# Attention stage: causal masking of the transposed scores moved from TensorE mask matmuls before the exp to GpSimd selects on the probabilities

A Trainium2 kernel in raw Bass, reviewed for correctness before it was run.

## The reference

~~~python
import numpy as np
import jax
import jax.numpy as jnp
def _softmax(x, axis=-1):
    return jax.nn.softmax(x, axis=axis)
def _gelu(x):
    return jax.nn.gelu(x, approximate=True)
def _silu(x):
    return jax.nn.silu(x)
def _sigmoid(x):
    return jax.nn.sigmoid(x)
def _layernorm(x, axis=-1, eps=1e-05):
    m = jnp.mean(x, axis=axis, keepdims=True)
    v = jnp.var(x, axis=axis, keepdims=True)
    return (x - m) / jnp.sqrt(v + eps)
def _scatter_add(tgt, idx, src, axis=0):
    return tgt.at[idx].add(src)
def _segment_sum(src, seg, n):
    return jax.ops.segment_sum(src, seg, n)
kernel_name = 'mk_adaln_d2_jaxref_r4_c640fb'
def setup_inputs(seed: int=0):
    np.random.seed(seed)
    _w = jnp.asarray
    def _L0_attn_setup():
        import jax, jax.numpy as jnp
        import numpy as np
        B, L, H, I, K, G = (2, 1024, 256, 512, 4, 8)
        EPS = 1e-05
        def _layernorm(x, g, b):
            m = x.mean(-1, keepdims=True)
            v = jnp.var(x, axis=-1, keepdims=True)
            return (x - m) * jax.lax.rsqrt(v + EPS) * g + b
        key = jax.random.key(seed)
        ks = jax.random.split(key, 8)
        s = 0.02
        return {'hidden_states': jax.random.normal(ks[0], (B, L, H), jnp.float32), 'in_proj_w': jax.random.normal(ks[1], (2 * I, H), jnp.float32) * s, 'conv_w': jax.random.normal(ks[2], (I, I // G, K), jnp.float32) * s, 'conv_b': jax.random.normal(ks[3], (I,), jnp.float32) * s, 'ln_g': jnp.ones((I,), jnp.float32), 'ln_b': jnp.zeros((I,), jnp.float32), 'fc_w': jax.random.normal(ks[4], (H, I), jnp.float32) * s, 'fc_b': jnp.zeros((H,), jnp.float32), 'cproj_w': jax.random.normal(ks[5], (I, H), jnp.float32) * s, 'cproj_b': jnp.zeros((I,), jnp.float32), 'out_w': jax.random.normal(ks[6], (H, I), jnp.float32) * s}
    _L0_attn_in = _L0_attn_setup()
    def _L0_ffn_setup():
        import jax, jax.numpy as jnp
        import numpy as np
        from jax import lax
        T, B, I, M, O = (64, 64, 256, 256, 256)
        def _xavier(key, shape):
            fan_out, fan_in = shape
            limit = float(np.sqrt(6.0 / (fan_in + fan_out)))
            return jax.random.uniform(key, shape, jnp.float32, -limit, limit)
        key = jax.random.key(seed)
        ks = jax.random.split(key, 9)
        x = jax.random.normal(ks[0], (T, B, I), jnp.float32)
        return {'x': x, 'wf': _xavier(ks[1], (M, I)), 'uf': _xavier(ks[2], (M, M)), 'bf': jnp.zeros((M,), jnp.float32), 'wi': _xavier(ks[3], (M, I)), 'ui': _xavier(ks[4], (M, M)), 'bi': jnp.zeros((M,), jnp.float32), 'wc': _xavier(ks[5], (M, I)), 'uc': _xavier(ks[6], (M, M)), 'bc': jnp.zeros((M,), jnp.float32), 'wo': _xavier(ks[7], (O, I)), 'uo': _xavier(ks[8], (O, M)), 'bo': jnp.zeros((O,), jnp.float32), 'in_c': jnp.zeros((M,), jnp.float32)}
    _L0_ffn_in = _L0_ffn_setup()
    _L0_c = _w((lambda *s: np.random.randn(*s).astype(np.float32) * 0.05)(16, 256))
    _L0_wmod = _w((lambda *s: np.random.randn(*s).astype(np.float32) * 0.05)(256, 6 * 256) * 256 ** (-0.5))
    def _L1_attn_setup():
        import jax, jax.numpy as jnp
        import numpy as np
        import math
        B, T, C, H = (2, 512, 256, 16)
        HD = C // H
        SCALE = 1.0 / math.sqrt(HD)
        def _e8_head_dirs(n_heads: int) -> np.ndarray:
            roots = []
            for i in range(8):
                for j in range(i + 1, 8):
                    for si in (-1.0, 1.0):
                        for sj in (-1.0, 1.0):
                            r = np.zeros(8, dtype=np.float32)
                            r[i] = si
                            r[j] = sj
                            roots.append(r)
            roots = np.stack(roots)
            roots = roots / np.linalg.norm(roots, axis=1, keepdims=True)
            return roots[:n_heads]
        key = jax.random.key(seed)
        k1, k2, k3, k4 = jax.random.split(key, 4)
        x = jax.random.normal(k1, (B, T, C), dtype=jnp.float32)
        w_qkv = jax.random.normal(k2, (C, 3 * C), dtype=jnp.float32) * (1.0 / math.sqrt(C))
        w_out = jax.random.normal(k3, (C, C), dtype=jnp.float32) * (1.0 / math.sqrt(C))
        head_scales = jax.random.normal(k4, (H,), dtype=jnp.float32) * 0.1
        head_dirs = jnp.asarray(_e8_head_dirs(H))
        return {'x': x, 'w_qkv': w_qkv, 'w_out': w_out, 'head_scales': head_scales, 'head_dirs': head_dirs}
    _L1_attn_in = _L1_attn_setup()
    def _L1_ffn_setup():
        import jax, jax.numpy as jnp
        import numpy as np
        B, S, H = (4, 512, 256)
        E = 8
        GS = 2
        NG = E // GS
        F = int(H * 4 * (2.0 / 3.0))
        key = jax.random.key(seed)
        ks = jax.random.split(key, 7)
        sc_h = 1.0 / np.sqrt(H)
        sc_f = 1.0 / np.sqrt(F)
        return {'x': jax.random.normal(ks[0], (B, S, H), dtype=jnp.float32), 'Wr': jax.random.normal(ks[1], (H, E), dtype=jnp.float32) * sc_h, 'br': jnp.zeros((E,), dtype=jnp.float32), 'W_up': jax.random.normal(ks[2], (NG, H, F), dtype=jnp.float32) * sc_h, 'b_up': jax.random.normal(ks[3], (NG, F), dtype=jnp.float32) * 0.01, 'W_down': jax.random.normal(ks[4], (E, F, H), dtype=jnp.float32) * sc_f, 'b_down': jax.random.normal(ks[5], (E, H), dtype=jnp.float32) * 0.01}
    _L1_ffn_in = _L1_ffn_setup()
    _L1_c = _w((lambda *s: np.random.randn(*s).astype(np.float32) * 0.05)(16, 256))
    _L1_wmod = _w((lambda *s: np.random.randn(*s).astype(np.float32) * 0.05)(256, 6 * 256) * 256 ** (-0.5))
    _d = {'L0_attn_hidden_states': _L0_attn_in['hidden_states'], 'L0_attn_in_proj_w': _L0_attn_in['in_proj_w'], 'L0_attn_conv_w': _L0_attn_in['conv_w'], 'L0_attn_conv_b': _L0_attn_in['conv_b'], 'L0_attn_ln_g': _L0_attn_in['ln_g'], 'L0_attn_ln_b': _L0_attn_in['ln_b'], 'L0_attn_fc_w': _L0_attn_in['fc_w'], 'L0_attn_fc_b': _L0_attn_in['fc_b'], 'L0_attn_cproj_w': _L0_attn_in['cproj_w'], 'L0_attn_cproj_b': _L0_attn_in['cproj_b'], 'L0_attn_out_w': _L0_attn_in['out_w'], 'L0_ffn_wf': _L0_ffn_in['wf'], 'L0_ffn_uf': _L0_ffn_in['uf'], 'L0_ffn_bf': _L0_ffn_in['bf'], 'L0_ffn_wi': _L0_ffn_in['wi'], 'L0_ffn_ui': _L0_ffn_in['ui'], 'L0_ffn_bi': _L0_ffn_in['bi'], 'L0_ffn_wc': _L0_ffn_in['wc'], 'L0_ffn_uc': _L0_ffn_in['uc'], 'L0_ffn_bc': _L0_ffn_in['bc'], 'L0_ffn_wo': _L0_ffn_in['wo'], 'L0_ffn_uo': _L0_ffn_in['uo'], 'L0_ffn_bo': _L0_ffn_in['bo'], 'L0_ffn_in_c': _L0_ffn_in['in_c'], 'L0_c': _L0_c, 'L0_wmod': _L0_wmod, 'L1_attn_w_qkv': _L1_attn_in['w_qkv'], 'L1_attn_w_out': _L1_attn_in['w_out'], 'L1_attn_head_scales': _L1_attn_in['head_scales'], 'L1_attn_head_dirs': _L1_attn_in['head_dirs'], 'L1_ffn_Wr': _L1_ffn_in['Wr'], 'L1_ffn_br': _L1_ffn_in['br'], 'L1_ffn_W_up': _L1_ffn_in['W_up'], 'L1_ffn_b_up': _L1_ffn_in['b_up'], 'L1_ffn_W_down': _L1_ffn_in['W_down'], 'L1_ffn_b_down': _L1_ffn_in['b_down'], 'L1_c': _L1_c, 'L1_wmod': _L1_wmod}
    _x0 = _d['L0_attn_hidden_states']
    _d['L0_attn_hidden_states'] = jax.random.normal(jax.random.fold_in(jax.random.key(seed), 1), (16, 512, 256), dtype=_x0.dtype)
    del _x0
    return _d
def reference(L0_attn_hidden_states, L0_attn_in_proj_w, L0_attn_conv_w, L0_attn_conv_b, L0_attn_ln_g, L0_attn_ln_b, L0_attn_fc_w, L0_attn_fc_b, L0_attn_cproj_w, L0_attn_cproj_b, L0_attn_out_w, L0_ffn_wf, L0_ffn_uf, L0_ffn_bf, L0_ffn_wi, L0_ffn_ui, L0_ffn_bi, L0_ffn_wc, L0_ffn_uc, L0_ffn_bc, L0_ffn_wo, L0_ffn_uo, L0_ffn_bo, L0_ffn_in_c, L0_c, L0_wmod, L1_attn_w_qkv, L1_attn_w_out, L1_attn_head_scales, L1_attn_head_dirs, L1_ffn_Wr, L1_ffn_br, L1_ffn_W_up, L1_ffn_b_up, L1_ffn_W_down, L1_ffn_b_down, L1_c, L1_wmod):
    def _L0_attn_ref(hidden_states, in_proj_w, conv_w, conv_b, ln_g, ln_b, fc_w, fc_b, cproj_w, cproj_b, out_w):
        import jax, jax.numpy as jnp
        import numpy as np
        B, L, H, I, K, G = (2, 1024, 256, 512, 4, 8)
        EPS = 1e-05
        def _layernorm(x, g, b):
            m = x.mean(-1, keepdims=True)
            v = jnp.var(x, axis=-1, keepdims=True)
            return (x - m) * jax.lax.rsqrt(v + EPS) * g + b
        p = hidden_states @ in_proj_w.T
        h, gate = (p[..., :I], p[..., I:])
        gate = jax.nn.silu(gate)
        hc = jnp.transpose(h, (0, 2, 1))
        conv = jax.lax.conv_general_dilated(hc, conv_w, window_strides=(1,), padding=[(K - 1, 0)], feature_group_count=G, dimension_numbers=('NCH', 'OIH', 'NCH'))
        conv = conv + conv_b[None, :, None]
        h = jnp.transpose(conv, (0, 2, 1)) * gate
        residual = h
        hn = _layernorm(h, ln_g, ln_b)
        m = jax.nn.silu(hn @ fc_w.T + fc_b) @ cproj_w.T + cproj_b
        h = m + residual
        return h @ out_w.T
    def _L0_ffn_ref(x, wf, uf, bf, wi, ui, bi, wc, uc, bc, wo, uo, bo, in_c):
        import jax, jax.numpy as jnp
        import numpy as np
        from jax import lax
        T, B, I, M, O = (64, 64, 256, 256, 256)
        def _xavier(key, shape):
            fan_out, fan_in = shape
            limit = float(np.sqrt(6.0 / (fan_in + fan_out)))
            return jax.random.uniform(key, shape, jnp.float32, -limit, limit)
        batch = x.shape[1]
        c0 = jnp.broadcast_to(in_c, (batch, in_c.shape[0]))
        def step(c, xt):
            ft = jax.nn.sigmoid(xt @ wf.T + c @ uf.T + bf)
            it = jax.nn.sigmoid(xt @ wi.T + c @ ui.T + bi)
            gt = jnp.tanh(xt @ wc.T + c @ uc.T + bc)
            c = ft * c + it * gt
            return (c, None)
        c_final, _ = lax.scan(step, c0, x)
        h = jnp.tanh(jnp.einsum('tbi,oi->tbo', x, wo) + c_final @ uo.T + bo)
        return h
    def _L1_attn_ref(x, w_qkv, w_out, head_scales, head_dirs):
        import jax, jax.numpy as jnp
        import numpy as np
        import math
        B, T, C, H = (2, 512, 256, 16)
        HD = C // H
        SCALE = 1.0 / math.sqrt(HD)
        def _e8_head_dirs(n_heads: int) -> np.ndarray:
            roots = []
            for i in range(8):
                for j in range(i + 1, 8):
                    for si in (-1.0, 1.0):
                        for sj in (-1.0, 1.0):
                            r = np.zeros(8, dtype=np.float32)
                            r[i] = si
                            r[j] = sj
                            roots.append(r)
            roots = np.stack(roots)
            roots = roots / np.linalg.norm(roots, axis=1, keepdims=True)
            return roots[:n_heads]
        Bx, Tx, Cx = x.shape
        qkv = (x @ w_qkv).reshape(Bx, Tx, 3, H, HD)
        qkv = jnp.transpose(qkv, (2, 0, 3, 1, 4))
        q, k, v = (qkv[0], qkv[1], qkv[2])
        scores = jnp.einsum('bhqd,bhkd->bhqk', q, k) * SCALE
        causal = jnp.tril(jnp.ones((Tx, Tx), dtype=bool))
        scores = jnp.where(causal[None, None], scores, -jnp.inf)
        q_proj = jnp.einsum('bhtd,hd->bht', q[..., :8], head_dirs)
        k_proj = jnp.einsum('bhtd,hd->bht', k[..., :8], head_dirs)
        geo_bias = q_proj[..., :, None] * k_proj[..., None, :]
        scores = scores + head_scales[None, :, None, None] * geo_bias
        attn = jax.nn.softmax(scores, axis=-1)
        out = jnp.einsum('bhqk,bhkd->bhqd', attn, v)
        out = jnp.transpose(out, (0, 2, 1, 3)).reshape(Bx, Tx, Cx)
        return out @ w_out
    def _L1_ffn_ref(x, Wr, br, W_up, b_up, W_down, b_down):
        import jax, jax.numpy as jnp
        import numpy as np
        B, S, H = (4, 512, 256)
        E = 8
        GS = 2
        NG = E // GS
        F = int(H * 4 * (2.0 / 3.0))
        b, s, h = x.shape
        n_tok = b * s
        k = n_tok // E
        xf = x.reshape(n_tok, h)
        logits = xf @ Wr + br
        Sm = jax.nn.softmax(logits, axis=-1)
        G_t, idx_t = jax.lax.top_k(Sm.T, k)
        G = G_t.T
        idx = idx_t.T
        tokens = xf[idx]
        group = jnp.arange(E) // GS
        Wu = W_up[group]
        bu = b_up[group]
        mid = jax.nn.silu(jnp.einsum('keh,ehf->kef', tokens, Wu) + bu)
        out = jnp.einsum('kef,efh->keh', mid, W_down) + b_down
        y = jnp.zeros_like(xf).at[idx].add(G[..., None] * out)
        return y.reshape(b, s, h)
    x = L0_attn_hidden_states
    mod = (_silu(L0_c) @ L0_wmod).reshape(L0_c.shape[0], 6, 1, -1)
    sa, ca, ga, sb, cb, gb = (mod[:, 0], mod[:, 1], mod[:, 2], mod[:, 3], mod[:, 4], mod[:, 5])
    ga = (2 * (ga >= 0) - 1) * jnp.maximum(jnp.abs(ga), 0.25)
    gb = (2 * (gb >= 0) - 1) * jnp.maximum(jnp.abs(gb), 0.25)
    h = _layernorm(x, axis=-1) * (1 + ca) + sa
    x = x + ga * _L0_attn_ref(h, L0_attn_in_proj_w, L0_attn_conv_w, L0_attn_conv_b, L0_attn_ln_g, L0_attn_ln_b, L0_attn_fc_w, L0_attn_fc_b, L0_attn_cproj_w, L0_attn_cproj_b, L0_attn_out_w)
    h = _layernorm(x, axis=-1) * (1 + cb) + sb
    x = x + gb * _L0_ffn_ref(h, L0_ffn_wf, L0_ffn_uf, L0_ffn_bf, L0_ffn_wi, L0_ffn_ui, L0_ffn_bi, L0_ffn_wc, L0_ffn_uc, L0_ffn_bc, L0_ffn_wo, L0_ffn_uo, L0_ffn_bo, L0_ffn_in_c)
    mod = (_silu(L1_c) @ L1_wmod).reshape(L1_c.shape[0], 6, 1, -1)
    sa, ca, ga, sb, cb, gb = (mod[:, 0], mod[:, 1], mod[:, 2], mod[:, 3], mod[:, 4], mod[:, 5])
    ga = (2 * (ga >= 0) - 1) * jnp.maximum(jnp.abs(ga), 0.25)
    gb = (2 * (gb >= 0) - 1) * jnp.maximum(jnp.abs(gb), 0.25)
    h = _layernorm(x, axis=-1) * (1 + ca) + sa
    x = x + ga * _L1_attn_ref(h, L1_attn_w_qkv, L1_attn_w_out, L1_attn_head_scales, L1_attn_head_dirs)
    h = _layernorm(x, axis=-1) * (1 + cb) + sb
    x = x + gb * _L1_ffn_ref(h, L1_ffn_Wr, L1_ffn_br, L1_ffn_W_up, L1_ffn_b_up, L1_ffn_W_down, L1_ffn_b_down)
    return x
_drawn_inputs = setup_inputs
def setup_inputs(seed=0):
    import zlib
    import numpy as np
    out = dict(_drawn_inputs(seed))
    spreads = {'L0_attn_ln_g': (1.0, 0.6),
     'L0_attn_ln_b': (0.0, 0.8),
     'L0_attn_fc_b': (0.0, 0.8),
     'L0_attn_cproj_b': (0.0, 0.6),
     'L0_ffn_bf': (0.0, 0.8),
     'L0_ffn_bi': (0.0, 0.8),
     'L0_ffn_bc': (0.0, 0.564),
     'L0_ffn_bo': (0.0, 1.845),
     'L0_ffn_in_c': (0.0, 0.8),
     'L1_ffn_br': (0.0, 2.0)}
    factors = {'L0_attn_in_proj_w': 5.836,
     'L0_attn_conv_w': 5.895,
     'L0_attn_conv_b': 8.0,
     'L0_attn_fc_w': 5.948,
     'L0_attn_cproj_w': 5.727,
     'L0_attn_out_w': 3.456,
     'L0_ffn_uf': 4.352,
     'L0_ffn_ui': 3.627,
     'L1_attn_head_scales': 8.0,
     'L1_attn_head_dirs': 8.0,
     'L1_ffn_b_up': 64.0,
     'L1_ffn_b_down': 64.0,
     'L1_ffn_Wr': 3.02,
     'L1_ffn_W_up': 3.042,
     'L1_ffn_W_down': 2.845}
    for name, (base, spread) in spreads.items():
        noise = np.random.default_rng([zlib.crc32(name.encode()), seed]).standard_normal(out[name].shape)
        drawn = base * np.exp(spread * noise) if base else spread * noise
        out[name] = jnp.asarray(drawn.astype(out[name].dtype))
    for name, factor in factors.items():
        out[name] = (out[name] * factor).astype(out[name].dtype)
    return out
~~~

## The kernel before

This version passed the check below.

Parts that the change does not touch are left out, as marked.

~~~python
from contextlib import ExitStack
import numpy as np
import concourse.bass as bass
from concourse import mybir
F32 = mybir.dt.float32
F32R = mybir.dt.float32r
BF16 = mybir.dt.bfloat16
I32 = mybir.dt.int32
U32 = mybir.dt.uint32
ALU = mybir.AluOpType
ACT = mybir.ActivationFunctionType
AX = mybir.AxisListType
P = 128
NB = 16
T = 512
TT = T // P
D = 256
DK = D // P
NT = NB * TT
INNER = 512
IK = INNER // P
TAPS = 4
EPS = 1e-5
BANK = 512
SHIFT_A, SCALE_A, GATE_A, SHIFT_B, SCALE_B, GATE_B = 0, 2, 4, 6, 8, 10
class Signal:
    def __init__(self, ctx, nc, name, per=1, before=0):
        self.sem = ctx.enter_context(nc.semaphore(name))
# ... lines 29 to 35 left out
def program(nc, t, out):
    with ExitStack() as outer:
        def keep(name, shape, dt=F32):
            return outer.enter_context(nc.sbuf_tensor(name, shape, dt))
        ps = outer.enter_context(nc.psum_tensor("psum", [P, 8, BANK], F32))
# ... lines 41 to 60 left out
def finish_modulation(dve, table, sign, ready, scaled, signed, scales, gates):
# ... lines 62 to 64 left out
    for n, j in enumerate(gates):
        gate = table[:, j:j + 2, :]
        dve.tensor_scalar(sign[:, n], gate, 0.0, 2.0, ALU.is_ge, ALU.mult).then_inc(signed, 1)
        dve.wait_ge(signed, 4 * n + 1)
        dve.tensor_scalar(sign[:, n], sign[:, n], -1.0, None, ALU.add).then_inc(signed, 1)
# ... lines 70 to 73 left out
def mixer_stage(nc, t, ps, mem):
    x, ident, mod = mem["x"], mem["ident"], mem["mod0"]
    with ExitStack() as ctx:
        def sb(name, shape, dt=F32):
            return ctx.enter_context(nc.sbuf_tensor(name, shape, dt))
# ... lines 79 to 113 left out
        (GATE0, OUTT, CONV, LNT, MEAN, FC, VQ, VB, OUT, H0) = (0, 4, 6, 10, 12, 13, 15, 16, 17, 19)
        def bank(slot):
            return ps[:, slot % 8, :]
        pads, x_rest = signal("pads"), signal("x_loaded")
# ... lines 118 to 128 left out
        EARLY = 4
# ... lines 130 to 141 left out
        MOD_BANK, SUM_BANK, COMB_BANK = 7, 4, 5
        MOD_A = 4
        def sem(name):
            return ctx.enter_context(nc.semaphore("mw_" + name))
# ... lines 146 to 150 left out
        IN_H, IN_GATE = slice(0, INNER), slice(INNER, 2 * INNER)
        PIECES = ((f_in[:, :, IN_H], [w[:, :, IN_H] for w in w_in]), (f_in[:, :, IN_GATE], [w[:, :, IN_GATE] for w in w_in]),
                  (f_conv, [w[:, :, :] for w in w_conv]), (f_out, [w[:, :, :] for w in w_out]),
                  (f_fcg, [w[:, :, :] for w in w_fc]), (f_comb, [w[:, :, :] for w in w_comb]))
        H_W, GATE_W, CONV_W, OUT_W, FC_W, COMB_W = range(6)
# ... lines 156 to 436 left out
        def _(dve):
# ... lines 438 to 467 left out
            dve.wait_ge(*xs(NB - 1, 2))
        def pool_rstd(pool, i):
            pool.wait_ge(*s_eps(i, 1))
            pool.tensor_tensor(rstd[:, :], var_eps[:, :], mem["neg_half"][:, :], ALU.pow).then_inc(s_pow.sem, 1)
# ... lines 472 to 567 left out
def recurrent_stage(nc, t, ps, mem):
    x, ident, mod = mem["x"], mem["ident"], mem["mod0"]
    STEPS = NB
    with ExitStack() as ctx:
        def sb(name, shape, dt=F32):
            return ctx.enter_context(nc.sbuf_tensor("rc_" + name, shape, dt))
# ... lines 574 to 585 left out
        with ExitStack() as ctx_w:
            full = [ctx_w.enter_context(nc.sbuf_tensor(f"rc_full{n}", [P, DK, D], F32)) for n in range(4)]
            in_c = ctx_w.enter_context(nc.sbuf_tensor("rc_in_c", [P, DK], F32))
            loaded = [ctx_w.enter_context(nc.semaphore(f"rc_loaded{n}")) for n in range(len(names))]
            small, hi, lo, start = (ctx_w.enter_context(nc.semaphore("rcw_" + n)) for n in ("small", "hi", "lo", "start"))
# ... lines 591 to 618 left out
        with ExitStack() as ctx:
# ... lines 620 to 628 left out
            F, I, G = 0, 1, 2
# ... lines 630 to 638 left out
            cop, coe = sig("outc_product"), sig("outc_kept")
            def bank(slot):
                return ps[:, slot, :]
            SIDE = 6
            LEFT = (("wi", "ui"), ("wc", "uc"), ("wf", "uf"))
            ORDER = (I, G, F)
# ... lines 645 to 733 left out
            def _(dve):
# ... lines 735 to 742 left out
                dve_step(dve, STEPS - 1, True)
            def pool_rstd(pool, i):
                pool.wait_ge(*s_eps(i, 1))
                pool.tensor_tensor(rstd[:, :], var_eps[:, :], mem["neg_half"][:, :], ALU.pow).then_inc(s_pow.sem, 1)
# ... lines 747 to 752 left out
            def _(pool):
                pool_rstd(pool, 0)
                pool_rstd(pool, 1)
                with pool.Fori(0, STEPS - 2) as i:
                    pool_new(pool, i)
                    pool_rstd(pool, i + 2)
                pool_new(pool, STEPS - 2)
                pool_new(pool, STEPS - 1)
            def act_hT(act, i):
                act.wait_ge(*lnt(i, 1))
                act.nop(nofuse=True)
                for f in range(DK):
                    act.activation(hT[:, f, :], bank(SIDE + f), ACT.Identity,
# ... lines 766 to 770 left out
            def act_out(act, i):
                for m in range(DK):
                    act.wait_ge(*op(i, m + 1))
                    act.nop(nofuse=True)
                    act.activation(out_x[:, m, bass.ds(i * T, T)], bank(SIDE + m), ACT.Identity,
                                   bias=bias[:, 3, m:m + 1]).then_inc(oe.sem, 1)
            def act_c_hi(act, i):
                for m in range(DK):
                    if not (isinstance(i, int) and i < 0):
                        act.wait_ge(*cu(i, m + 1))
                    act.activation(c_s[0][:, m, :], c[:, m, :], ACT.Copy).then_inc(ch.sem, 1)
# ... lines 782 to 804 left out
        with ExitStack() as ctx:
# ... lines 806 to 809 left out
            wmod_in, mod_done, raw, mod_scaled, signed = (ctx.enter_context(nc.semaphore("rt_" + n)) for n in (
                "wmod", "mod_product", "mod_raw", "mod_scaled", "mod_signed"))
            MOD_BANK = 4
# ... lines 813 to 817 left out
            def _(pool):
# ... lines 819 to 825 left out
                with pool.Fori(1, NB // 2) as i:
                    for u in range(2):
                        if u == 0:
                            pool.wait_ge(*th(i - 1, 1))
                        else:
                            pool.wait_ge(*th(i - 1, 2))
                        pool.nop(nofuse=True)
                        pool.tensor_tensor(z[u][:, :, :], out_x[:, :, bass.ds((2 * i + u) * T, T)], out_c[:, :, :],
                                           ALU.add).then_inc(zs.sem, 1)
            @block.scalar
            def _(act):
                def step(i, u, first):
# ... lines 838 to 841 left out
                    act.wait_ge(*th(i, u + 1))
                    act.nop(nofuse=True)
                    for m in range(DK):
                        last = act.activation(d[u][:, m, :], d[u][:, m, :], ACT.Copy,
# ... lines 846 to 892 left out
def sb2(ctx, nc, name, shape, dt=F32):
    return ctx.enter_context(nc.sbuf_tensor(name, shape, dt))
HEADS = 16
HD = 16
GROUP = 4
NG = HEADS // GROUP
AHEAD = 7
ATT_SCALE = HD ** -0.5
Q_PARTS = (0, 0, 0, 1, 1, 2)
K_PARTS = (0, 1, 2, 0, 1, 0)
LOADS = ((0, (0, 3), slice(0, 1)), (0, (3, 5), slice(1, 2)), (0, (5, 6), slice(2, 3)),
         (1, (0, 3), slice(0, 3)), (1, (3, 5), slice(0, 2)), (1, (5, 6), slice(0, 1)))
N_STORES = 2 * 3 * 2
STACK = len(Q_PARTS) * HD
N_SHIFT = 2
def attention_weights(nc, t, ps, mem, wq, wk, wv, wo, ident_b, mask_q, mask_k):
    with ExitStack() as ctx:
        def sb(name, shape, dt=F32):
            return ctx.enter_context(nc.sbuf_tensor("aw_" + name, shape, dt))
        def sem(name):
            return ctx.enter_context(nc.semaphore("aw_" + name))
        f_qT, f_q = sb("qT", [P, DK, D]), sb("q", [P, DK, D])
        f_k, f_v, f_o = sb("k", [P, DK, D]), sb("v", [P, DK, D]), sb("o", [P, DK, D])
        dirs, sdirs, scales = sb("dirs", [HEADS, D]), sb("sdirs", [HEADS, D]), sb("scales", [HEADS, 1])
        form = sb("form", [P, DK, D])
        masks = sb("masks", [P, 2, P])
        small, big, fold, prod, hi, lo, const = (sem(n) for n in ("small", "big", "fold", "prod", "hi", "lo", "const"))
        block = ctx.enter_context(nc.Block())
        @block.sync
        def _(sp):
            sp.dma_start(dirs[:, :], t["head_dirs"]).then_inc(small, 16)
# ... lines 924 to 928 left out
            sp.dma_start(f_o[:, :, :], t["w_out1"].rearrange("(k p) n -> p k n", p=P)).then_inc(big, 16)
            sp.dma_start(masks[:, :, :], t["masks"].rearrange("n p m -> p n m")).then_inc(big, 16)
        @block.vector
        def _(dve):
            dve.wait_ge(small, 48)
            dve.tensor_scalar(sdirs[:, :], dirs[:, :], scales[:, 0:1], None, ALU.mult).then_inc(fold, 1)
            dve.wait_ge(prod, 1)
            dve.tensor_copy(form[:, :, :], ps[:, 0, :].rearrange("p (k n) -> p k n", k=DK)).then_inc(fold, 1)
            dve.wait_ge(fold, 2)
            for m in range(DK):
                d = form[:, m, m * P:(m + 1) * P]
                dve.scalar_tensor_tensor(d, mem["ident"][:, :], ATT_SCALE, d, ALU.mult, ALU.add).then_inc(fold, 1)
            dve.wait_ge(prod, 2)
            dve.tensor_copy(f_q[:, :, :], ps[:, 1, :].rearrange("p (k n) -> p k n", k=DK)).then_inc(fold, 1)
            dve.wait_ge(big, 64)
            dve.tensor_copy(ident_b[:, :], mem["ident"][:, :]).then_inc(const, 1)
            dve.tensor_copy(mask_q[:, :], masks[:, 0, :]).then_inc(const, 1)
            dve.tensor_copy(mask_k[:, :], masks[:, 1, :]).then_inc(const, 1)
            for n, (f, w) in enumerate(((f_q, wq), (f_k, wk), (f_v, wv), (f_o, wo))):
                dve.wait_ge(hi, n + 1)
                dve.tensor_tensor(w[1][:, :, :], f[:, :, :], w[0][:, :, :].bitcast(F32), ALU.subtract).then_inc(lo, 1)
            dve.wait_ge(lo, 4)
            dve.wait_ge(const, 3)
        @block.scalar
        def _(act):
            for n, (f, w) in enumerate(((f_q, wq), (f_k, wk), (f_v, wv), (f_o, wo))):
                if n == 0:
                    act.wait_ge(fold, 5)
                if n == 1:
                    act.wait_ge(big, 64)
                act.activation(w[0][:, :, :], f[:, :, :], ACT.Copy).then_inc(hi, 1)
        @block.tensor
        def _(pe):
            pe.wait_ge(fold, 1)
            for m in range(DK):
                last = pe.matmul(ps[:, 0, m * D:(m + 1) * D], dirs[:, m * P:(m + 1) * P], sdirs[:, :],
                                 start=True, stop=True)
            last.then_inc(prod, 1)
            pe.wait_ge(fold, 4)
            for m in range(DK):
                for k in range(DK):
                    last = pe.matmul(ps[:, 1, m * D:(m + 1) * D], f_qT[:, k, m * P:(m + 1) * P], form[:, k, :],
                                     start=(k == 0), stop=(k == DK - 1))
            last.then_inc(prod, 1)
def attention_stage(nc, t, ps, mem):
    x, ident, mod = mem["x"], mem["ident"], mem["mod1"]
    with ExitStack() as ctx:
        def sb(name, shape, dt=F32):
            return ctx.enter_context(nc.sbuf_tensor("at_" + name, shape, dt))
        def pair(name, shape):
            return sb(name + "_hi", shape, F32R), sb(name + "_lo", shape, F32R)
        def signal(name, per=1, before=0):
            return Signal(ctx, nc, "at_" + name, per, before)
        wq, wk, wv, wo = (pair(n, [P, DK, D]) for n in ("wq", "wk", "wv", "wo"))
        ident_b, mask_q, mask_k = (sb(n, [P, P], BF16) for n in ("ident_b", "mask_q", "mask_k"))
        attention_weights(nc, t, ps, mem, wq, wk, wv, wo, ident_b, mask_q, mask_k)
        parts_dram = nc.dram_tensor("qk_parts", (2, 3, HD, HEADS, T), BF16, kind="Internal").ap()
        q_stack = sb("q_stack", [P, HEADS, T], BF16)
        k_stack = sb("k_stack", [P, HEADS, T], BF16)
        probs = sb("probs", [P, GROUP + 1, 1280])
        values = sb("values", [P, TT, HEADS, 32])
        stats, moments = sb("stats", [P, TT, 6]), sb("moments", [P, TT, 2])
        var_eps, rstd = sb("var_eps", [P, TT]), sb("rstd", [P, TT])
        v_tok = sb("v_tok", [P, TT, D])
        xn = sb("xn", [P, TT, D])
        hT = sb("hT", [P, DK, T])
        rest = hT
        hT_s = pair("hT", [P, DK, T])
        qk_parts = [sb(n, [P, 3, DK, T], BF16) for n in ("q_parts", "k_parts")]
        top = sb("top", [P, HEADS, TT])
        neg_top = sb("neg_top", [HEADS, N_SHIFT, P], BF16)
        oT = sb("oT", [P, T])
        recip = sb("recip", [P, TT, GROUP])
# ... lines 1002 to 1007 left out
        MAX_TILES = (((3, 0),), ((2, 0), (0, 384)), ((1, 0),))
        def slot(h):
            return GROUP if h % (2 * GROUP) == GROUP else h % GROUP
        ST_PLACE = {0: (0, 0), 1: (1, 0), 3: (1, 384), 2: (2, 0)}
        P_COL = {0: 0, 1: 512, 3: 896, 2: 1024}
        const = signal("const")
        s_stat, s_mom, s_eps = signal("stat", TT), signal("moments", TT), signal("eps")
        s_pow, s_xn = signal("rstd"), signal("xn", TT)
        lnt, hTf, hTh, hTl = (signal(n, DK) for n in ("ln_turned", "hT_full", "hT_hi", "hT_lo"))
        vp, ve, vs = signal("v_product", 2), signal("v_kept", 2), signal("v_spread")
        qp, q1, qr, q2, q3 = (signal(n, 4) for n in ("qk_product", "qk_part1", "qk_rest", "qk_part2", "qk_part3"))
        stored = signal("stored", 16 * N_STORES)
        loaded = [signal(f"loaded{g}", 16 * len(LOADS)) for g in range(NG)]
        mxp, mxr = signal("max_scores", 3 * HEADS), signal("max", 4 * HEADS)
        mtp, neg, row = signal("max_turned", NG), signal("neg_max", N_SHIFT * NG), [signal(f"max_row{g}", 16 * N_SHIFT) for g in range(NG)]
        stp, ex = signal("scores", 3 * HEADS), signal("exp", 3 * HEADS)
        pv, oe, otp, rc, on = (signal(n, NG) for n in ("pv", "oT_kept", "oT_turned", "recip", "o_normal"))
        yp, yh, yl = signal("o_turned", DK), signal("o_hi", DK), signal("o_lo", DK)
        wp, dl, hp, xs = signal("out_product", DK), signal("delta", DK), signal("delta_turned", 2), signal("x_added", 2)
        block = ctx.enter_context(nc.Block())
        def pe_max(pe, b, h, f):
            if h % GROUP == 0 and f == 0:
                pe.wait_ge(*loaded[h // GROUP](b, loaded[0].per))
            n = 3 * h + f
            if n >= 2:
                pe.wait_ge(*mxr(b, 4 * ((n - 2) // 3) + (1, 3, 4)[(n - 2) % 3]))
            elif not (isinstance(b, int) and b == 0):
                pe.wait_ge(*mxr(b - 1, 4 * HEADS - 1 + n))
            for qt, col in MAX_TILES[f]:
                w = (qt + 1) * P
                out = bank(MAX0 + n % 2)[:, col:col + w]
                pe.matmul(out, q_stack[0:STACK, h, qt * P:(qt + 1) * P], k_stack[0:STACK, h, 0:w],
                          start=True, stop=True)
                last = pe.matmul(bank(MAX0 + n % 2)[:, col + w - P:col + w], ident_b[:, :], mask_q[:, :],
                                 start=False, stop=True, skip_group_check=True)
            last.then_inc(mxp.sem, 1)
        def pe_scores(pe, b, h, f, first):
            if h % GROUP == 0 and f == 0:
                pe.wait_ge(*row[h // GROUP](b, row[0].per))
            if h:
                pe.wait_ge(*ex(b, 3 * (h - 1) + f + 1))
            elif not first:
                pe.wait_ge(*ex(b - 1, 3 * (HEADS - 1) + f + 1))
            for kt in ((0,), (1, 3), (2,))[f]:
                bk, col = ST_PLACE[kt]
                w = T - kt * P
                pe.matmul(bank(bk)[:, col:col + w], k_stack[0:STACK + N_SHIFT, h, kt * P:(kt + 1) * P],
                          q_stack[0:STACK + N_SHIFT, h, kt * P:T], start=True, stop=True)
                last = pe.matmul(bank(bk)[:, col:col + P], ident_b[:, :], mask_k[:, :],
                                 start=False, stop=True, skip_group_check=True)
            last.then_inc(stp.sem, 1)
        def pe_pv(pe, b, g):
            pe.wait_ge(*ex(b, 3 * GROUP * (g + 1)))
            if g == 0:
                pe.wait_ge(*vs(b, 1))
                if not (isinstance(b, int) and b == 0):
                    pe.wait_ge(*oe(b - 1, NG))
            else:
                pe.wait_ge(*oe(b, g))
            for kt in range(TT):
                for hh in range(GROUP):
                    w = T - kt * P
                    last = pe.matmul(bank(PV_BANK)[32 * hh:32 * hh + 32, kt * P:T], values[:, kt, GROUP * g + hh, :],
                                     probs[:, slot(GROUP * g + hh), P_COL[kt]:P_COL[kt] + w], start=(kt == 0), stop=(kt == TT - 1),
                                     tile_position=(0, 32 * hh), skip_group_check=True)
            last.then_inc(pv.sem, 1)
        def pe_values(pe, b):
            for n in range(2):
                for a in range(2):
                    for k in range(DK):
                        tile = slice((2 * n + a) * P, (2 * n + a + 1) * P)
                        last = product3(pe, bank((SIDE_A, SIDE_B)[n])[:, a * D:(a + 1) * D],
                                        [h[:, k, tile] for h in hT_s], [w[:, k, :] for w in wv], k == 0, k == DK - 1)
                last.then_inc(vp.sem, 1)
        def pe_turn_ln(pe, b, f):
# ... lines 1083 to 1087 left out
        def pe_qk(pe, n):
            w, m = (wq, wk)[n // 2], n % 2
            for k in range(DK):
                last = product3(pe, bank((SIDE_A, SIDE_B)[m]), [v[:, k, m * P:(m + 1) * P] for v in w],
                                [h[:, k, :] for h in hT_s], k == 0, k == DK - 1)
            last.then_inc(qp.sem, 1)
        def pe_turn_max(pe, b, g):
            pe.wait_ge(*mxr(b, 4 * GROUP * (g + 1)))
            pe.transpose(bank(PV_BANK)[0:HEADS, 0:P], top[:, GROUP * g:GROUP * (g + 1), :].rearrange("p h q -> p (h q)"),
                         ident[:, :]).then_inc(mtp.sem, 1)
        def pe_turn_o(pe, b, g, side):
# ... lines 1099 to 1108 left out
        def pe_out(pe, b, m):
            pe.wait_ge(*yl(b, DK))
            for k in range(DK):
                last = product3(pe, bank((SIDE_A, SIDE_B)[m]), [v[:, k, m * P:(m + 1) * P] for v in wo],
                                [h[:, k, :] for h in o_s], k == 0, k == DK - 1)
            last.then_inc(wp.sem, 1)
# ... lines 1115 to 1121 left out
        def pe_batch(pe, i, first, last, turn):
            for h in range(HEADS):
                for f in range(3):
                    if f == 2 and h % GROUP == 0 and not (first and h == 0):
                        pe.wait_ge(*neg(i, N_SHIFT * (h // GROUP + 1)))
                        pe_pv(pe, *((i, h // GROUP - 1) if h else (i - 1, NG - 1)))
                    pe_scores(pe, i, h, f, first)
                    if h + AHEAD < HEADS:
                        pe_max(pe, i, h + AHEAD, f)
                    elif not last:
                        pe_max(pe, i + 1, h + AHEAD - HEADS, f)
                if h % GROUP == 1 and not (last and h + GROUP > HEADS):
                    g = h // GROUP
                    if g:
                        pe.wait_ge(*oe(i, g))
                    else:
                        pe.wait_ge(*(neg(i, N_SHIFT) if first else oe(i - 1, NG)))
                    pe_turn_max(pe, *((i, g + 1) if g + 1 < NG else (i + 1, 0)))
                if h in (0, 1) and not last:
# ... lines 1141 to 1183 left out
        def _(pe):
# ... lines 1185 to 1200 left out
            pe_turn_max(pe, 0, 0)
            pe.wait_ge(const.sem, 3)
            pe_batch(pe, 0, True, False, True)
            with pe.Fori(1, NB - 2) as i:
# ... lines 1205 to 1282 left out
        def dve_add(dve, b, n):
            dve.wait_ge(*hp(b, n + 1))
            tiles = x[:, bass.ds(b * TT + 2 * n, 2), :]
            dve.tensor_tensor(tiles, tiles, bank(SIDE_B).rearrange("p (a d) -> p a d", a=2), ALU.add).then_inc(xs.sem, 1)
        def dve_batch(dve, i, first, last, norm):
            for h in range(HEADS):
                if h == 15 and norm:
                    dve_max(dve, i + 1, h + AHEAD - HEADS, (0, 1))
                    dve_hT_lo(dve, i + 2)
                    dve_max(dve, i + 1, h + AHEAD - HEADS, (2,))
                elif h + AHEAD < HEADS:
                    dve_max(dve, i, h + AHEAD)
                elif not last:
                    dve_max(dve, i + 1, h + AHEAD - HEADS)
                if h % GROUP == 1 and not (last and h + GROUP > HEADS):
                    g = h // GROUP
                    dve_neg_max(dve, *((i, g + 1) if g + 1 < NG else (i + 1, 0)))
# ... lines 1300 to 1312 left out
                if h == 11 and not first:
                    dve_add(dve, i - 1, 1)
                if h == 8 and norm:
                    dve_stats(dve, i + 2)
                if h == 12 and norm:
                    dve_norm(dve, i + 2)
                if h == 13:
                    dve_normal(dve, i, 2, SIDE_A)
        @block.vector
        def _(dve):
# ... lines 1323 to 1327 left out
            for n in range(4):
                dve_qk_rest(dve, 0, n)
            dve.memset(k_stack[STACK:STACK + N_SHIFT, :, :], 1.0).then_inc(const.sem, 1)
            dve.memset(values[:, :, :, HD:HD + 1], 1.0).then_inc(const.sem, 1)
            dve.memset(values[:, :, :, HD + 1:], 0.0).then_inc(const.sem, 1)
            dve_hT_lo(dve, 1)
            for h in range(AHEAD):
# ... lines 1335 to 1347 left out
        def act_exp(act, b, h, first):
# ... lines 1349 to 1353 left out
            for f, w in enumerate((512, 512, 256)):
                act.wait_ge(*stp(b, 3 * h + f + 1))
                act.activation(probs[:, slot(h), 512 * f:512 * f + w], bank(f)[:, 0:w], ACT.Exp).then_inc(ex.sem, 1)
        def act_keep_oT(act, b, g):
            act.wait_ge(*pv(b, g + 1))
            if not (isinstance(b, int) and b == 0 and g == 0):
                act.wait_ge(*(otp(b, g) if g else otp(b - 1, NG)))
            act.activation(oT[:, :], bank(PV_BANK), ACT.Copy).then_inc(oe.sem, 1)
        def act_values(act, b):
            for n in range(2):
                act.wait_ge(*vp(b, n + 1))
                if n == 0 and not (isinstance(b, int) and b == 0):
                    act.wait_ge(*vs(b - 1, 1))
                act.activation(v_tok[:, 2 * n:2 * n + 2, :], bank((SIDE_A, SIDE_B)[n]).rearrange(
                    "p (a d) -> p a d", a=2), ACT.Copy).then_inc(ve.sem, 1)
        def act_hT(act, b):
            for k, f in enumerate((1, 0)):
                act.wait_ge(*lnt(b, k + 1))
                if k == 0 and not (isinstance(b, int) and b == 0):
                    act.wait_ge(*q3(b - 1, 4))
                act.nop(nofuse=True)
                act.activation(hT[:, f, :], bank((SIDE_A, SIDE_B)[f]), ACT.Identity,
                               bias=mod[:, SHIFT_A + f, bass.ds(b, 1)],
                               scale=mod[:, SCALE_A + f, bass.ds(b, 1)]).then_inc(hTf.sem, 1)
            for k, f in enumerate((1, 0)):
                act.wait_ge(*hTf(b, k + 1))
                if k == 0 and not (isinstance(b, int) and b == 0):
                    act.wait_ge(*vp(b - 1, 2))
                act.activation(hT_s[0][:, f, :], hT[:, f, :], ACT.Copy).then_inc(hTh.sem, 1)
        def act_qk(act, b, n):
            act.wait_ge(*qp(b, n + 1))
            if n == 0 and not (isinstance(b, int) and b == 0):
                act.wait_ge(*stored(b - 1, stored.per))
            act.activation(qk_parts[n // 2][:, 0, n % 2, :], bank((SIDE_A, SIDE_B)[n % 2]), ACT.Copy).then_inc(q1.sem, 1)
# ... lines 1388 to 1394 left out
        def act_delta(act, b, m):
            act.wait_ge(*wp(b, m + 1))
            act.nop(nofuse=True)
            act.activation(delta[:, m, :], bank((SIDE_A, SIDE_B)[m]), ACT.Copy,
                           scale=mod[:, GATE_A + m, bass.ds(b, 1)]).then_inc(dl.sem, 1)
        def act_batch(act, i, first, last, turn):
            for h in range(HEADS):
                act_exp(act, i, h, first)
                if h % GROUP == 0 and not (first and h == 0):
# ... lines 1404 to 1418 left out
        def _(act):
# ... lines 1420 to 1425 left out
            act_values(act, 0)
            act_hT(act, 1)
            act_batch(act, 0, True, False, True)
            with act.Fori(1, NB - 2) as i:
                act_batch(act, i, False, False, True)
            act_batch(act, NB - 2, False, False, False)
            act_batch(act, NB - 1, False, True, False)
            b = NB - 1
            act_keep_oT(act, b, NG - 1)
            act_o_hi(act, b)
            for m in range(DK):
                act_delta(act, b, m)
        def pool_rstd(pool, b):
            pool.wait_ge(*s_eps(b, 1))
            pool.tensor_tensor(rstd[:, :], var_eps[:, :], mem["neg_half"][:, :], ALU.pow).then_inc(s_pow.sem, 1)
        def pool_qk3(pool, b):
            for n in range(4):
                pool.wait_ge(*q2(b, n + 1))
                pool.tensor_tensor(qk_parts[n // 2][:, 2, n % 2, :], rest[:, n % 2, :], qk_parts[n // 2][:, 1, n % 2, :],
                                   ALU.subtract).then_inc(q3.sem, 1)
        def pool_values(pool, b):
            pool.wait_ge(*ve(b, 2))
            if isinstance(b, int) and b == 0:
                pool.wait_ge(const.sem, 3)
            else:
                pool.wait_ge(*pv(b - 1, NG))
            pool.nop(nofuse=True)
            pool.tensor_copy(values[:, :, :, 0:HD], v_tok[:, :, :].rearrange("p a (h c) -> p a h c", h=HEADS)
                             ).then_inc(vs.sem, 1)
        @block.gpsimd
        def _(pool):
            pool_rstd(pool, 0)
            pool_rstd(pool, 1)
            pool_qk3(pool, 0)
            pool_values(pool, 0)
            pool_qk3(pool, 1)
            pool_rstd(pool, 2)
            with pool.Fori(1, NB - 2) as i:
                pool_values(pool, i)
                pool_qk3(pool, i + 1)
                pool_rstd(pool, i + 2)
            pool_values(pool, NB - 2)
            pool_qk3(pool, NB - 1)
            pool_values(pool, NB - 1)
        def sp_store(sp, b, side):
            if side == 0 and not (isinstance(b, int) and b == 0):
                sp.wait_ge(*loaded[NG - 1](b - 1, loaded[0].per))
            sp.wait_ge(*q3(b, 2 * side + 2))
            for j in range(3):
                for m in range(2):
                    sp.dma_start(parts_dram[side, j, :, 8 * m:8 * m + 8, :].rearrange("c h t -> h c t"),
                                 qk_parts[side][:, j, m, :]).then_inc(stored.sem, 16)
        def sp_load(sp, b, g):
            if not (isinstance(b, int) and b == 0):
                sp.wait_ge(*stp(b - 1, 3 * GROUP * (g + 1)))
            if g == 0:
                sp.wait_ge(*stored(b, stored.per))
            for side, n, parts in LOADS:
                src = parts_dram[side, parts, :, GROUP * g:GROUP * (g + 1), :]
                if src.shape[0] == 1 and n[1] - n[0] > 1:
                    src = src.to_broadcast([n[1] - n[0], HD, GROUP, T])
                sp.dma_start((q_stack, k_stack)[side][n[0] * HD:n[1] * HD, GROUP * g:GROUP * (g + 1), :], src
                             ).then_inc(loaded[g].sem, 16)
        def sp_row(sp, b, g):
            sp.wait_ge(*neg(b, N_SHIFT * (g + 1)))
            for j in range(N_SHIFT):
                sp.dma_start(q_stack[STACK + j:STACK + j + 1, GROUP * g:GROUP * (g + 1), :].rearrange(
                    "a h (q p) -> a (h q) p", p=P), neg_top[:, j, :]).then_inc(row[g].sem, 16)
        def sp_batch(sp, i, last):
# ... lines 1495 to 1517 left out
EXPERTS = 8
CAP = NB * T // EXPERTS
SLOTS = CAP // P
CHUNKS = CAP // T
FF = 682
FK = -(-FF // P)
PER_GROUP = 2
GROUPS = EXPERTS // PER_GROUP
SEQ = NB * T // 512
ROUNDS = 15
ROW = D + EXPERTS + D
def router_stage(nc, t, ps, mem, rows_dram, logits):
    x, ident, mod = mem["x"], mem["ident"], mem["mod1"]
    with ExitStack() as ctx:
        def sb(name, shape, dt=F32):
            return ctx.enter_context(nc.sbuf_tensor("ro_" + name, shape, dt))
# ... lines 1534 to 1536 left out
        ones = sb("ones", [P, P])
        diag = [sb(f"diag{u}", [P, DK, P]) for u in range(2)]
        gate_row = [sb(f"gate_row{u}", [P, D]) for u in range(2)]
        stats, moments, var_eps, rstd, xn = ([sb(f"{n}{u}", [P, TT] + tail) for u in range(2)] for n, tail in (
# ... lines 1541 to 1546 left out
        lnt, hTf, lgp, lgs, bp, be = (signal(n) for n in (
            "ln_turned", "hT", "logit_product", "logits", "turned_back", "h_kept"))
        dg, gp, gk = (signal(n) for n in ("diag", "gate_product", "gate_kept"))
        stored = [signal(f"stored{u}", 32) for u in range(2)]
        block = ctx.enter_context(nc.Block())
# ... lines 1552 to 1567 left out
        def _(pe):
# ... lines 1569 to 1577 left out
            def route(b, u, first):
# ... lines 1579 to 1585 left out
                for f in range(DK):
                    last = pe.matmul(ps[:, 4 * u + 1, f * P:(f + 1) * P], ones[:, :], diag[u][:, f, :],
                                     start=True, stop=True)
                last.then_inc(gp.sem, 1)
# ... lines 1590 to 1612 left out
        def _(dve):
            def statistics(b, u):
# ... lines 1615 to 1617 left out
                for n in range(TT):
                    dve.wait_ge(*s_stat(b, n + 1))
                    dve.nop(nofuse=True)
                    dve.bn_aggr(moments[u][:, n, :], stats[u][:, n, :]).then_inc(s_mom.sem, 1)
                dve.wait_ge(*s_mom(b, TT))
                dve.tensor_scalar(var_eps[u][:, :], moments[u][:, :, 1], EPS, None, ALU.add).then_inc(s_eps.sem, 1)
            def norm(b, u, first):
                if not first:
                    dve.wait_ge(*lnt(b - 2, 1))
# ... lines 1627 to 1711 left out
def choose_stage(nc, t, ps, mem, rows_dram, logits, index, staging, out):
    ident = mem["ident"]
    with ExitStack() as ctx:
        def sb(name, shape, dt=F32):
            return ctx.enter_context(nc.sbuf_tensor("ch_" + name, shape, dt))
        def sem(name):
            return ctx.enter_context(nc.semaphore("ch_" + name))
# ... lines 1719 to 1733 left out
        WIDE = P + 3
        TILE, START_HIGH, START_LOW = P, P + 1, P + 2
        STRIPE = 32
        STRIPES = P // STRIPE
# ... lines 1738 to 1785 left out
        def _(dve):
# ... lines 1787 to 1817 left out
            with dve.Fori(0, ROUNDS) as i:
                dve.wait_ge(s, i * 3 + base)
                dve.nop(nofuse=True)
                dve.tensor_tensor(cand[:, :], thr[:, 0:1].to_broadcast([P, 3]),
# ... lines 1822 to 1828 left out
                dve.tensor_scalar(reached[:, :], ps[:, 1, 0:3], float(CAP), 0.0, ALU.is_ge, ALU.add,
                                  accum_out=n_reached[:, :]).then_inc(s, 1)
                dve.wait_ge(s, i * 3 + (base + 1))
                dve.tensor_scalar(step[:, :], n_reached[:, :], units[:, bass.ds(i, 1)], None, ALU.mult).then_inc(s, 1)
                dve.wait_ge(s, i * 3 + (base + 2))
                dve.tensor_tensor(thr[:, :], thr[:, :], step[:, :], ALU.bitwise_or).then_inc(s, 1)
            n[0] += 3 * ROUNDS
# ... lines 1836 to 1928 left out
def expert_stage(nc, t, ps, mem, rows_dram, index, staging, out):
    rows_out = out.rearrange("b t d -> (b t) d")
    ident = mem["ident"]
    PER_LOOP = PER_GROUP * CHUNKS
    with ExitStack() as ctx:
        def sb(name, shape, dt=F32):
            return ctx.enter_context(nc.sbuf_tensor("ex_" + name, shape, dt))
# ... lines 1936 to 2159 left out
def moe_stage(nc, t, ps, mem, out):
    rows_dram = nc.dram_tensor("token_rows", (NB * T, ROW), F32, kind="Internal").ap()
    with ExitStack() as ctx:
        index = ctx.enter_context(nc.sbuf_tensor("slot_tokens", [P, EXPERTS, SLOTS], I32))
        staging = {
            "f_up": ctx.enter_context(nc.sbuf_tensor("w_up_loaded", [P, DK, FK * P], F32)),
            "f_down": [ctx.enter_context(nc.sbuf_tensor(f"w_down_loaded{e}", [P, FK, D], F32)) for e in range(PER_GROUP)],
# ... lines 2167 to 2169 left out
        with ExitStack() as ctx_l:
            logits = ctx_l.enter_context(nc.sbuf_tensor("logits", [P, NT, EXPERTS], F32))
# ... lines 2172 to 2174 left out
def _layout(i):
    c = np.ascontiguousarray
    def col(name):
        return np.asarray(i[name]).reshape(-1, P).T
    conv_w = np.asarray(i["L0_attn_conv_w"])
# ... lines 2180 to 2202 left out
    a = {
# ... lines 2204 to 2214 left out
        "trials": np.tile(units[:, None] * np.arange(1, 4, dtype=np.int32), (P, 1, 1)),
        "units": np.tile(units.astype(np.float32), (P, 1)), "same_expert": same.astype(np.float32),
        "before": before.astype(np.float32), "iota": np.tile(np.arange(P, dtype=np.float32), (P, 1)),
        "p_col": np.arange(P, dtype=np.float32)[:, None],
        "tile_no": np.tile((TT * np.arange(SEQ)[None, :] + np.arange(TT)[:, None]).astype(np.float32), (P, 1, 1)),
# ... lines 2220 to 2222 left out
def kernel(**inputs):
# ... lines 2224 to 2227 left out
    t = {n: nc.dram_tensor("in_" + n, a.shape, mybir.dt.from_np(a.dtype), kind="ExternalInput").ap()
         for n, a in arrays.items()}
    out = nc.dram_tensor("out", (NB, T, D), F32, kind="ExternalOutput").ap()
# ... lines 2231 to 2234 left out
~~~

## The change

The transposed scores used to be masked by an extra identity-times-`mask_k` matmul on each diagonal block before the exponential. This version removes those matmuls. GpSimd instead zeroes the entries with query before key in the four diagonal blocks of `probs`, using two `affine_select` instructions per head, and a new signal `kept` gates the value product. The other GpSimd work (`pool_values`, `pool_qk3`, `pool_rstd`) is interleaved between heads in `pool_batch`, so TensorE is relieved and GpSimd fills idle time.

~~~diff
--- before.py
+++ after.py
@@ -904,9 +904,9 @@
          (1, (0, 3), slice(0, 3)), (1, (3, 5), slice(0, 2)), (1, (5, 6), slice(0, 1)))
 N_STORES = 2 * 3 * 2
 STACK = len(Q_PARTS) * HD
 N_SHIFT = 2
-def attention_weights(nc, t, ps, mem, wq, wk, wv, wo, ident_b, mask_q, mask_k):
+def attention_weights(nc, t, ps, mem, wq, wk, wv, wo, ident_b, mask_q):
     with ExitStack() as ctx:
         def sb(name, shape, dt=F32):
             return ctx.enter_context(nc.sbuf_tensor("aw_" + name, shape, dt))
         def sem(name):
@@ -942,14 +942,13 @@
             dve.tensor_copy(f_q[:, :, :], ps[:, 1, :].rearrange("p (k n) -> p k n", k=DK)).then_inc(fold, 1)
             dve.wait_ge(big, 64)
             dve.tensor_copy(ident_b[:, :], mem["ident"][:, :]).then_inc(const, 1)
             dve.tensor_copy(mask_q[:, :], masks[:, 0, :]).then_inc(const, 1)
-            dve.tensor_copy(mask_k[:, :], masks[:, 1, :]).then_inc(const, 1)
             for n, (f, w) in enumerate(((f_q, wq), (f_k, wk), (f_v, wv), (f_o, wo))):
                 dve.wait_ge(hi, n + 1)
                 dve.tensor_tensor(w[1][:, :, :], f[:, :, :], w[0][:, :, :].bitcast(F32), ALU.subtract).then_inc(lo, 1)
             dve.wait_ge(lo, 4)
-            dve.wait_ge(const, 3)
+            dve.wait_ge(const, 2)
         @block.scalar
         def _(act):
             for n, (f, w) in enumerate(((f_q, wq), (f_k, wk), (f_v, wv), (f_o, wo))):
                 if n == 0:
@@ -979,10 +978,10 @@
             return sb(name + "_hi", shape, F32R), sb(name + "_lo", shape, F32R)
         def signal(name, per=1, before=0):
             return Signal(ctx, nc, "at_" + name, per, before)
         wq, wk, wv, wo = (pair(n, [P, DK, D]) for n in ("wq", "wk", "wv", "wo"))
-        ident_b, mask_q, mask_k = (sb(n, [P, P], BF16) for n in ("ident_b", "mask_q", "mask_k"))
-        attention_weights(nc, t, ps, mem, wq, wk, wv, wo, ident_b, mask_q, mask_k)
+        ident_b, mask_q = (sb(n, [P, P], BF16) for n in ("ident_b", "mask_q"))
+        attention_weights(nc, t, ps, mem, wq, wk, wv, wo, ident_b, mask_q)
         parts_dram = nc.dram_tensor("qk_parts", (2, 3, HD, HEADS, T), BF16, kind="Internal").ap()
         q_stack = sb("q_stack", [P, HEADS, T], BF16)
         k_stack = sb("k_stack", [P, HEADS, T], BF16)
         probs = sb("probs", [P, GROUP + 1, 1280])
@@ -1019,9 +1018,9 @@
         stored = signal("stored", 16 * N_STORES)
         loaded = [signal(f"loaded{g}", 16 * len(LOADS)) for g in range(NG)]
         mxp, mxr = signal("max_scores", 3 * HEADS), signal("max", 4 * HEADS)
         mtp, neg, row = signal("max_turned", NG), signal("neg_max", N_SHIFT * NG), [signal(f"max_row{g}", 16 * N_SHIFT) for g in range(NG)]
-        stp, ex = signal("scores", 3 * HEADS), signal("exp", 3 * HEADS)
+        stp, ex, kept = signal("scores", 3 * HEADS), signal("exp", 3 * HEADS), signal("past_kept", 2 * HEADS)
         pv, oe, otp, rc, on = (signal(n, NG) for n in ("pv", "oT_kept", "oT_turned", "recip", "o_normal"))
         yp, yh, yl = signal("o_turned", DK), signal("o_hi", DK), signal("o_lo", DK)
         wp, dl, hp, xs = signal("out_product", DK), signal("delta", DK), signal("delta_turned", 2), signal("x_added", 2)
         block = ctx.enter_context(nc.Block())
@@ -1050,15 +1049,13 @@
                 pe.wait_ge(*ex(b - 1, 3 * (HEADS - 1) + f + 1))
             for kt in ((0,), (1, 3), (2,))[f]:
                 bk, col = ST_PLACE[kt]
                 w = T - kt * P
-                pe.matmul(bank(bk)[:, col:col + w], k_stack[0:STACK + N_SHIFT, h, kt * P:(kt + 1) * P],
-                          q_stack[0:STACK + N_SHIFT, h, kt * P:T], start=True, stop=True)
-                last = pe.matmul(bank(bk)[:, col:col + P], ident_b[:, :], mask_k[:, :],
-                                 start=False, stop=True, skip_group_check=True)
+                last = pe.matmul(bank(bk)[:, col:col + w], k_stack[0:STACK + N_SHIFT, h, kt * P:(kt + 1) * P],
+                                 q_stack[0:STACK + N_SHIFT, h, kt * P:T], start=True, stop=True)
             last.then_inc(stp.sem, 1)
         def pe_pv(pe, b, g):
-            pe.wait_ge(*ex(b, 3 * GROUP * (g + 1)))
+            pe.wait_ge(*kept(b, 2 * GROUP * (g + 1)))
             if g == 0:
                 pe.wait_ge(*vs(b, 1))
                 if not (isinstance(b, int) and b == 0):
                     pe.wait_ge(*oe(b - 1, NG))
@@ -1437,10 +1434,10 @@
                 act_delta(act, b, m)
         def pool_rstd(pool, b):
             pool.wait_ge(*s_eps(b, 1))
             pool.tensor_tensor(rstd[:, :], var_eps[:, :], mem["neg_half"][:, :], ALU.pow).then_inc(s_pow.sem, 1)
-        def pool_qk3(pool, b):
-            for n in range(4):
+        def pool_qk3(pool, b, ns=range(4)):
+            for n in ns:
                 pool.wait_ge(*q2(b, n + 1))
                 pool.tensor_tensor(qk_parts[n // 2][:, 2, n % 2, :], rest[:, n % 2, :], qk_parts[n // 2][:, 1, n % 2, :],
                                    ALU.subtract).then_inc(q3.sem, 1)
         def pool_values(pool, b):
@@ -1451,23 +1448,35 @@
                 pool.wait_ge(*pv(b - 1, NG))
             pool.nop(nofuse=True)
             pool.tensor_copy(values[:, :, :, 0:HD], v_tok[:, :, :].rearrange("p a (h c) -> p a h c", h=HEADS)
                              ).then_inc(vs.sem, 1)
+        def pool_keep(pool, b, h):
+            pool.wait_ge(*ex(b, 3 * h + 3))
+            pool.nop(nofuse=True)
+            diag = probs[:, slot(h), 0:2 * 512].rearrange("p (a c) -> p a c", a=2)[:, :, 0:P]
+            pool.affine_select(diag, diag, [[0, 2], [1, P]], ALU.is_ge, 0.0, base=0, channel_multiplier=-1).then_inc(kept.sem, 1)
+            diag = probs[:, slot(h), P_COL[3]:P_COL[3] + 2 * P].rearrange("p (a c) -> p a c", a=2)
+            pool.affine_select(diag, diag, [[0, 2], [1, P]], ALU.is_ge, 0.0, base=0, channel_multiplier=-1).then_inc(kept.sem, 1)
+        def pool_batch(pool, i, last, norm):
+            for h in range(HEADS):
+                pool_keep(pool, i, h)
+                if h == 0 and not (isinstance(i, int) and i == 0):
+                    pool_values(pool, i)
+                if h in (0, 1) and not last:
+                    pool_qk3(pool, i + 1, (2 * h, 2 * h + 1))
+                if h == 10 and norm:
+                    pool_rstd(pool, i + 2)
         @block.gpsimd
         def _(pool):
             pool_rstd(pool, 0)
             pool_rstd(pool, 1)
             pool_qk3(pool, 0)
             pool_values(pool, 0)
-            pool_qk3(pool, 1)
-            pool_rstd(pool, 2)
+            pool_batch(pool, 0, False, True)
             with pool.Fori(1, NB - 2) as i:
-                pool_values(pool, i)
-                pool_qk3(pool, i + 1)
-                pool_rstd(pool, i + 2)
-            pool_values(pool, NB - 2)
-            pool_qk3(pool, NB - 1)
-            pool_values(pool, NB - 1)
+                pool_batch(pool, i, False, True)
+            pool_batch(pool, NB - 2, False, False)
+            pool_batch(pool, NB - 1, True, False)
         def sp_store(sp, b, side):
             if side == 0 and not (isinstance(b, int) and b == 0):
                 sp.wait_ge(*loaded[NG - 1](b - 1, loaded[0].per))
             sp.wait_ge(*q3(b, 2 * side + 2))
~~~

## The check

The check is the build for the chip, then a run in the instruction-level simulator with its race detector on. The run must end, and the outputs must be finite and agree with the reference within bounds. The ways it can end:

A. it passes
B. a data race: two accesses to the same memory (SBUF, PSUM or DRAM) that nothing orders, a PSUM bank conflict among them
C. a semaphore race: a wait that different increments can meet, or an increment or clear that is not ordered with a wait and can change what the wait sees
D. deadlock or hang: instructions wait on each other for ever, whether the build finds the cycle, the simulator stops, or the run times out
E. NaN or inf turns up in an output or on the way
F. wrong values: finite, but they differ from the reference by more than the check allows
G. a read of memory that was never written or still holds another tile's data, or an access out of bounds
H. the build refuses the kernel: no space, an operand or instruction that the hardware rules do not allow, or a check of the builder such as low-precision accumulation
I. the chip stops the program with an error

## The review, before the run

**Select geometry.** `P_COL = {0: 0, 1: 512, 3: 896, 2: 1024}`. The first select views columns 0:1024 as two runs of 512 and takes 0:128 and 512:640, the diagonals of kt 0 and 1. The second views 896:1152 as two runs of 128, the diagonals of kt 3 and 2. The pattern `[[0, 2], [1, P]]` with `channel_multiplier=-1` gives c − p ≥ 0, so query ≥ key is kept. Correct.

**Probs ordering.** ACT writes, and Pool waits on `ex(b, 3 * h + 3)`, which covers all three pieces of the head. Pool rewrites in place and increments `kept` twice. `pe_pv` waits on `kept(b, 2 * GROUP * (g + 1))`, or 8 per group, and `per` is 32. Slot reuse by `act_exp` should be gated by `pv` in omitted lines. That gate now covers Pool too, because `pv` follows `kept`.

**Counts.**
- `kept`: 32 per batch in all 16 batches.
- `pool_qk3`: batch 0 in the prologue, then 1, 2..14 and 15.
- `pool_rstd`: 0 and 1, then 2, then 3..15.
- `pool_values`: 0, then 1..15.

All match the old totals. `kept` has one incrementing engine, in order.

**Deadlock.**
- `pool_keep(i, 0)` needs the h=0 exponentials. Their last score follows `pe_pv(i-1, NG-1)`, which needs `kept(i-1, 32)` from Pool's previous batch.
- `pool_values(i)` then waits for that same `pv`, and TensorE needs `vs(i)` only at h=4.
- `pool_qk3(i+1)` is finished after h=1, provided the omitted ACT and DVE code produces `q2` before h=4. The `pe_qk` placement at h 0 and 1 suggests it does.
- `pool_rstd(i+2)` at h=10 sits between `dve_stats` at h=8 and `dve_norm` at h=12. `exp(i, 10)` does not depend on DVE's h=12 work.

No cycle found.

**PSUM.** Each score block is now one matmul with `start=True, stop=True`. The kt=3 start clears only written-bits in bank 1, not kt=1's data, and nothing accumulates there afterwards. Safe.

**Build.** `mask_k` is gone from allocation, signature and the `const` count (3 to 2). GpSimd touches only SBUF. The positional argument order of `affine_select` is a small risk.

**Numerics: the place that deserves least trust.** `pe_max` still adds `mask_q`, so the shift rows in `q_stack` carry the maximum over causal keys only. The transposed scores are now unmasked when `act.activation(probs[...], bank(f)[:, 0:w], ACT.Exp)` runs. For a future key in the diagonal block, the argument is the future score minus the causal maximum, and nothing bounds it by zero.

The inputs make it large. `head_dirs` has unit rows times 8. `head_scales` is 0.1·N(0,1) times 8. With q and k entries near unit variance, each projection has deviation about 8. The bias is about 0.8·64 ≈ 51 times a product of three unit normals.

Query 0 sees only key 0 causally, while its tile holds 127 future keys. With a typical query projection and a key 2.5 deviations away, the excess is about 51·2.5 ≈ 128. Heads with a larger scale exceed 200. Fp32 exp overflows above about 88.7, so many of the 16·16·4 diagonal blocks will hold +inf.

The old mask matmul pushed these scores far negative before the exp. The select does discard the inf, since it fills 0.0 and does not multiply, so the final output could still be right. However, the ACT instruction itself writes inf to `probs`, and a check on finiteness along the way stops there. Only a simulator that tolerates non-finite intermediates lets this pass.

**Chances.** A 24, B 3, C 1, D 4, E 59, F 4, G 1, H 4, I 0.

Forecast: E

## The result

The version produced NaN or inf.

~~~text
NonfiniteError: dt.float32@psum_set:[[4096, 128], [1, 512]]_acted has 56 nonfinite elements, 0.08544921875%
~~~

## Why

**The fault.** The change takes the causal mask of the transposed scores out of the exponent and applies it afterwards. Three places together cause the message.

- `pe_scores` loses the second matmul, the one with `mask_k`. Each score block is now only `k_stack` against `q_stack` with the two shift rows.
- `pe_max` is unchanged. It still adds `mask_q` to the diagonal block before the maximum is taken, so the subtracted shift is the maximum over causal keys only.
- `act_exp` still runs `act.activation(probs[:, slot(h), 512 * f:512 * f + w], bank(f)[:, 0:w], ACT.Exp)` over the whole piece, diagonal blocks included.

For a causal entry the exponent is at most about zero. For an entry whose key lies after its query, it is that score minus a maximum that did not include it, and nothing bounds it. The geometric bias makes it large. `head_dirs` has unit rows times 8, so each projection deviates by about 8, and `head_scales` deviates by about 0.8. The bias therefore scales as 0.8·64 ≈ 51 times a product of normals. The first queries of the sequence have few causal keys, so a future score can exceed their maximum by more than 88.7, where fp32 exp becomes inf.

**The message.** The pattern `[[4096, 128], [1, 512]]` is one full PSUM bank: 4096 is the 8·512 row of `ps`. The share fits, since 56 / (128·512) = 0.0854 %. In `act_exp` the pieces f = 0 and f = 1 have this shape, and f = 2 has 256 columns.

Other activations also read a whole bank, for example `act_keep_oT`. An inf that reached the value product would spoil all 32 rows of its head and column, because even a zero in `values` times inf is NaN. That gives multiples of 32, and 56 is not one. The count fits single entries whose key lies after their query.

In program order, `pool_keep` waits on `ex(b, 3 * h + 3)`, which the activations raise on completion. The select that would discard these entries cannot run before the activation has written them.

**Repair (none is shown; not run).** The smallest is to mask before the exponential again:

- restore in `pe_scores` the line `last = pe.matmul(bank(bk)[:, col:col + P], ident_b[:, :], mask_k[:, :],` with its `start=False, stop=True, skip_group_check=True`;
- restore `mask_k` itself: its allocation, the parameter, the `tensor_copy` from `masks[:, 1, :]`, and the wait `dve.wait_ge(const, 3)`.

This cures the overflow, because the earlier version computed its scores this way and passed. The selects of `pool_keep` then change nothing of weight. If they and `kept` are removed, `pe_pv` needs its wait on `ex` back; `pool_batch` still issues `pool_values`, `pool_qk3` and `pool_rstd`. The redistribution of `pool_qk3`, `pool_values` and `pool_rstd` has nothing to do with it either.

Taking the maximum over the unmasked block instead would be a poor repair. A future score more than 100 above every causal one would drive the causal exponentials of that query towards zero, and its sum with them. Clamping the shifted score at zero before the exponential would keep the selects useful, at the cost of another pass over PSUM (not run).

**Not settled.** The message names no batch, head or piece, and does not separate inf from NaN. No run shows whether the output would have been right had the simulator accepted the intermediate, nor whether the new `pool_batch` order and `affine_select` calls hold up beyond this point.

## On a chip

The code suggests that a chip might return right results, since the select fills future entries with 0.0 before the value product reads them; the checker objects to the inf on the way. This rests on the code alone, and nothing shown runs `affine_select` over inf. The Trainium skill's page "ScalarE: Activation LUTs" says that exp overflows far positive and reports no error there.

## The review in hindsight

The forecast was right, in letter and in cause. The deciding step was to compare the two masks: "`pe_max` still adds `mask_q`, so the shift rows in `q_stack` carry the maximum over causal keys only", while the scores reach `ACT.Exp` unmasked. The review then took the input scales from `setup_inputs` and found an excess of about 128 against a limit of 88.7, which shows overflow is expected and not a rare corner.

It also separated two questions. The select discards the inf, so the output might still be right, but the activation writes the inf first. That separation kept it from passing the change on the strength of the correct select geometry.

One statement rests on inference: "The old mask matmul pushed these scores far negative". The contents of `masks` are in omitted lines; the earlier version's pass supports it. The estimate was worked for query 0. In the later tiles the maximum already covers at least 128 keys, so the estimate does not carry over to all of the 16·16·4 diagonal blocks.

## What to carry to other kernels

When a mask moves from before an exponential to after it, check what the subtracted maximum covers: entries outside the maximum have no upper bound in the exponent. Put the real input scales into the largest excess and compare it with 88.7 for fp32. A later select may remove the inf from the result, but a check on intermediates stops at the activation that wrote it.
